# A change to a kernel

A Trainium2 kernel in raw Bass. Each change is traced through the code before it is run; then its result is given, and at the end why.

## The inputs

From the reference program:

~~~python
kernel_name = 'mk_dlrm_tower_d1_rec_b0c5f4'
~~~

The reference program's inputs, by name, type and shape:

~~~text
dense_ctx: float32 [1024, 16]
ids: int32 [1024, 5]
tbl_0: float32 [1000, 1024]
tbl_1: float32 [1000, 1024]
tbl_2: float32 [10000, 1024]
tbl_3: float32 [1000, 1024]
tbl_4: float32 [10000, 1024]
W_top1: float32 [4112, 512]
b_top1: float32 [512]
W_top2: float32 [512, 256]
b_top2: float32 [256]
W_top3: float32 [256, 1]
L0_rec_W0: float32 [10, 1024, 1024]
L0_rec_b0: float32 [10, 1024]
L0_rec_G0w: float32 [4, 1024, 4]
L0_rec_G0b: float32 [4, 4]
L0_rec_Gs0w: float32 [1024, 10]
L0_rec_Gs0b: float32 [10]
L0_rec_W1: float32 [10, 1024, 1024]
L0_rec_b1: float32 [10, 1024]
L0_rec_G1w: float32 [4, 1024, 4]
L0_rec_G1b: float32 [4, 4]
~~~

## The kernel

This version passes the check below. Parts that the changes do not touch are left out, as marked.

~~~python
from contextlib import ExitStack
import numpy as np
import concourse.bass as bass
from concourse import mybir
B, D, T, NE = 1024, 1024, 4, 10
P = 128
HALVES, N = 2, 512
KT = D // P
NBT = N // P
EXPERTS = (8, 9, 0, 1, 2, 3, 4, 5, 6, 7)
DENSE = 16
TOP1, TOP2 = 512, 256
MT1, MT2 = TOP1 // P, TOP2 // P
STEP = 2 * KT
NG = T
LOGIT_ROWS = 66
ONES_ROW = 32
U_SH0, U_T0, U_SH1, U_DENSE = 0, STEP, STEP * (T + 1), STEP * (T + 2)
U_T1 = U_DENSE + 2
U_T1N = U_T1 + STEP
HALF_UNITS = U_T1N + (T - 1) * (STEP + MT1) + MT1
EUNITS = 2 * STEP * (T + 1)
HALF_STEPS = 2 * (T + 1) + T
GATED = 2 * T + 1
PAIRS = 8 * (T + 1) + 8 * T
BCASTS = 2 + 6 * T + 4 * T
GATE_LOADS = 16 + 32 * 2 * T
DENSE_COLS = TOP1 // 2 + N
Q4 = 4
ROWSETS = 5 * NBT
RAW = 4
def build(nc, ids, dense_t, tbl_0, tbl_1, tbl_2, tbl_3, tbl_4, w0, w1, w_top, w_dense, w_top2, w_top3,
          b0, b1, b_top1, b_top2, gs_w, g_w, g_b, comb_s, comb_t, gs_b, ident_in, out):
    f32, f32r, i32 = mybir.dt.float32, mybir.dt.float32r, mybir.dt.int32
    ALU, ACT, AX = mybir.AluOpType, mybir.ActivationFunctionType, mybir.AxisListType
    tables = (tbl_0, tbl_1, tbl_2, tbl_3, tbl_4)
    ctx = ExitStack()
    with ctx:
        def sb(name, shape, dt=f32):
            return ctx.enter_context(nc.sbuf_tensor(name, shape, dt))
        def bank(name):
            return ctx.enter_context(nc.psum_tensor(name, [P, N], f32))
        def sem(name):
            return ctx.enter_context(nc.semaphore(name))
        slots = sb("slots", [P, 5 * KT, N])
        act_hi = sb("act_hi", [P, KT, N], f32r)
        act_lo = sb("act_lo", [P, KT, N], f32r)
        eo_sh = sb("eo_sh", [P, 2 * KT, N])
# ... lines 49 to 57 left out
        gate_t = gw[0:12, :, :].rearrange("p k n -> p (k n)")[:, 0:N]
        comb = sb("comb", [ONES_ROW + 1, NE + NG])
        comb_sh, comb_tk = comb[:, 0:NE], comb[:, NE:]
        lg = sb("lg", [P, NBT, NE])
        small = sb("small", [P, 2 * NBT + 2])
        mx, rs, warm = small[:, 0:NBT], small[:, NBT:2 * NBT], small[:, 2 * NBT:]
        gsh = sb("gsh", [P, NBT, NE])
        g6 = sb("g6", [P, NBT, 6])
        g12 = sb("g12", [P, NBT, LOGIT_ROWS], f32r)
        pick = sb("pick", [12, 6], f32r)
        ident = prod[:, 0, 0:P]
        ident_r = sb("ident_r", [P, P], f32r)
        idx = sb("idx", [P, ROWSETS * HALVES * Q4], i32)
        bias0 = sb("bias0", [P, NE * KT])
        bias1 = sb("bias1", [P, NE * KT])
        tower_c = sb("tower_c", [P, MT1 + 2 * MT2])
        bias_t1, bias_t2, w3 = tower_c[:, 0:MT1], tower_c[:, MT1:MT1 + MT2], tower_c[:, MT1 + MT2:]
        main = [bank(f"main{i}") for i in range(2)]
        gps = [bank(f"gps{i}") for i in range(2)]
        top = [bank(f"top{i}") for i in range(MT1)]
        consts_in = sem("consts_in")
        idx_in = sem("idx_in")
        raw_in = [sem(f"raw_in{i}") for i in range(RAW)]
        dctx_in = [sem(f"dctx_in{i}") for i in range(2)]
        gw_in = sem("gw_in")
        ident_rdy = sem("ident_rdy")
        x_in = [sem(f"x_in{i}") for i in range(2)]
        idx_rdy = sem("idx_rdy")
        y_out = sem("y_out")
        hi_split = sem("hi_split")
        lo_split = sem("lo_split")
        act_hi_rdy = sem("act_hi_rdy")
        act_lo_rdy = sem("act_lo_rdy")
        act_free = sem("act_free")
        unit_done = sem("unit_done")
        evac_done = sem("evac_done")
        x_done = sem("x_done")
        pair_done = sem("pair_done")
        sh_done = sem("sh_done")
        gw_rdy = sem("gw_rdy")
        gw_step = sem("gw_step")
# ... lines 99 to 108 left out
        chain = sem("chain")
        h1_rdy = sem("h1_rdy")
        t2_done = sem("t2_done")
        h2_rdy = sem("h2_rdy")
        y_done = sem("y_done")
        y_rdy = sem("y_rdy")
        pre_rdy = sem("pre_rdy")
        block = ctx.enter_context(nc.Block())
        def rows(g):
            return (4, g) if g < NBT else (g // NBT - 1, g % NBT)
        def stage(g):
            return eo_b[:, 2 * (g % 2):2 * (g % 2) + 2, :].rearrange("p a (s n) -> p (a s) n", s=2)
        def places(h):
            return h * HALF_UNITS, h * (HALF_UNITS + 2)
        def steps(h):
            return h * HALF_STEPS, h * (HALF_STEPS + 1)
        @block.sync
        def _(sp):
            def unit(src, i, slot, U, parts=P, cols=KT * P):
                if not isinstance(U, int) or U >= RAW:
                    sp.wait_ge(hi_split, U - RAW + 1)
                    sp.wait_ge(lo_split, U - RAW + 1)
                sp.dma_start(raw[0:parts, slot, 0:cols],
                             src[bass.ds(i, 1), 0:parts, :].rearrange("a p n -> p (a n)"))\
                    .then_inc(raw_in[slot], 16)
            def stream(src, first, count, U, off, start=0):
                with sp.Fori(start, count // RAW) as i:
                    for c in range(RAW):
                        unit(src, first + i * RAW + c, (off + c) % RAW, U + i * RAW + c)
            def gate_load(g, q):
                sp.wait_ge(gw_rdy, q)
                sp.wait_ge(lt_done, q)
                sp.dma_start(gw_raw[:, 0:KT * NG], g_w[bass.ds(g, 1), :, :].rearrange("a p n -> p (a n)"))\
                    .then_inc(gw_in, 16)
                sp.dma_start(comb_tk[ONES_ROW:ONES_ROW + 1, :], g_b[bass.ds(g, 1), :]).then_inc(gw_in, 16)
            def top2(h, U):
                for d in range(2):
                    unit(w_top2, d, (U + d) % RAW, U + d, cols=2 * TOP2)
            def gated_stream(src, first, U, off, g, q, start=0):
                stream(src, first, STEP // 2, U, off, start)
                gate_load(g, q)
                stream(src, first + STEP // 2, STEP // 2, U + STEP // 2, off)
            for q in range(Q4):
                sp.dma_start(idx[q * 32:(q + 1) * 32, :], ids).then_inc(idx_in, 16)
            sp.dma_start(ident, ident_in).then_inc(ident_rdy, 16)
            sp.dma_start(gw_raw[:, :], gs_w).then_inc(gw_in, 16)
            for h in range(HALVES):
                (first, base), gated = places(h), h * GATED
                if h == 0:
                    for c in range(RAW):
                        unit(w0, c, c, c)
                gated_stream(w0, 0, first, first % RAW, 0, gated + 1, start=1 if h == 0 else 0)
                if h:
                    top2(h - 1, first + STEP)
                with sp.Fori(0, T) as t:
                    gated_stream(w0, STEP + t * STEP, base + U_T0 + t * STEP, 0, t + 1, gated + 2 + t)
                stream(w1, 0, STEP, base + U_SH1, 0)
                for d in range(2):
                    slot = (U_DENSE + d) % RAW
                    unit(w_dense, d, slot, base + U_DENSE + d, parts=DENSE, cols=TOP1 // 2)
                    sp.dma_start(raw[0:DENSE, slot, TOP1 // 2:DENSE_COLS], dense_t[:, h * N:(h + 1) * N])\
                        .then_inc(dctx_in[d], 16)
                off = U_T1 % RAW
                gated_stream(w1, STEP, base + U_T1, off, T + 1, gated + T + 2)
                with sp.Fori(0, T - 2) as t:
                    gated_stream(w1, 2 * STEP + t * STEP, base + U_T1N + t * (STEP + MT1), off, T + 2 + t,
                                 gated + T + 3 + t)
                    stream(w_top, t * MT1, MT1, base + U_T1N + STEP + t * (STEP + MT1), off)
                late = base + U_T1N + (T - 2) * (STEP + MT1)
                stream(w1, STEP * T, STEP // 2, late, off)
                if h + 1 < HALVES:
                    sp.wait_ge(gw_rdy, gated + GATED)
                    sp.dma_start(gw_raw[:, :], gs_w).then_inc(gw_in, 16)
                stream(w1, STEP * T + STEP // 2, STEP // 2, late + STEP // 2, off)
                stream(w_top, (T - 2) * MT1, MT1, late + STEP, off)
                stream(w_top, (T - 1) * MT1, MT1, late + STEP + MT1, off)
            top2(HALVES - 1, late + STEP + 2 * MT1)
        @block.gpsimd
        def _(pool):
            pool.wait_ge(idx_rdy, Q4)
            for h in range(HALVES):
                if h:
                    pool.wait_ge(pair_done, h * PAIRS)
                for g in range(ROWSETS):
                    t, bt = rows(g)
                    if g >= 2:
                        pool.wait_ge(x_done, h * ROWSETS + g - 1)
                    for s in range(Q4):
                        c = ((t * HALVES + h) * NBT + bt) * Q4 + s
                        pool.indirect_dma_start(
                            stage(g)[:, s, :], None, tables[t].rearrange("v (q n) -> (v q) n", q=Q4),
                            bass.IndirectOffsetOnAxis(ap=idx[:, c:c + 1], axis=0)).then_inc(x_in[g % 2], 16)
        @block.tensor
        def _(pe):
            def three(dst, lhs_hi, lhs_lo, rhs_hi, rhs_lo, start, stop):
                nc.tensor.matmul(dst, lhs_hi, rhs_hi, start=start, stop=False)
                nc.tensor.matmul(dst, lhs_hi, rhs_lo, start=False, stop=False)
                return nc.tensor.matmul(dst, lhs_lo, rhs_hi, start=False, stop=stop)
            def unit(dst, slot, U, S=None, last=False, start=True, stop=True, between=None):
                pe.wait_ge(hi_split, U + 1)
                pe.wait_ge(lo_split, U + 1)
                for k in range(KT):
                    if S is not None:
                        pe.wait_ge(act_hi_rdy, S * KT + k + 1)
                        pe.wait_ge(act_lo_rdy, S * KT + k + 1)
                    w = slice(k * P, (k + 1) * P)
                    mm = three(dst[:, :], w_hi[:, slot, w], w_lo[:, slot, w], act_hi[:, k, :], act_lo[:, k, :],
                               start and k == 0, stop and k == KT - 1)
                    if k == KT - 1:
                        mm.then_inc(unit_done, 1)
                    elif last:
                        mm.then_inc(act_free, 1)
                    if between:
                        between(k)
            def expert(u, U, E, **more):
                if not isinstance(E, int) or E >= 2:
                    pe.wait_ge(evac_done, E - 1)
                unit(main[u % 2], u % 2, U, **more)
            def logits(Q):
                def emit(k):
                    if k == 0:
                        pe.wait_ge(gw_rdy, Q + 1)
                        if not isinstance(Q, int) or Q:
                            pe.wait_ge(gt_evac, Q)
                    nc.tensor.matmul(gps[0][0:LOGIT_ROWS, :], gw[:, k, :], act_hi[:, k, :],
                                     start=(k == 0), stop=False, skip_group_check=True)
                    mm = nc.tensor.matmul(gps[0][0:LOGIT_ROWS, :], gw[:, k, :], act_lo[:, k, :],
                                          start=False, stop=(k == KT - 1), skip_group_check=True)
                    if k == KT - 1:
                        mm.then_inc(logit_done, 1)
                return emit
            def turn_logits(Q, R, shared):
                adder, n = (comb_sh, NE) if shared else (comb_tk, NG)
                def emit(k):
                    if k != 3:
                        return
                    pe.wait_ge(logit_evac, Q + 1)
                    pe.wait_ge(gw_in, shared if shared else gate_row(Q))
                    if not isinstance(R, int) or R:
                        pe.wait_ge(gb_rdy, R)
                    for bt in range(NBT):
                        mm = nc.tensor.matmul(gps[1][:, bt * n:(bt + 1) * n],
                                              logit_t[:, bt * P:(bt + 1) * P], adder, start=True, stop=True)
                    mm.then_inc(lt_done, 1)
                return emit
            def gate_row(Q):
                return gate_in_base[0] + Q * 32
            gate_in_base = [0]
            def turn_gates(Q):
                pe.wait_ge(g12_rdy, Q + 1)
                for bt in range(NBT):
                    mm = nc.tensor.matmul(gps[0][0:LOGIT_ROWS, bt * P:(bt + 1) * P], g12[:, bt, :], ident_r[:, :],
                                          start=True, stop=True)
                mm.then_inc(gt_done, 1)
            def broadcast(Q, R, order, places):
                def emit(k):
                    for n in [i for i, at in enumerate(places) if at == k]:
                        if n == 0:
                            pe.wait_ge(gt_evac, Q + 1)
                        if n >= 2:
                            pe.wait_ge(gb_rdy, R + n - 1)
                        j = order[n]
                        nc.tensor.matmul(gps[1 - n % 2][:, :], pick[:, j:j + 1].broadcast_to([12, P]),
                                         gate_t, start=True, stop=True).then_inc(bc_done, 1)
                return emit
# ... lines 274 to 279 left out
                def third(k):
                    if k == 1:
                        turn_gates(Q)
                    bc(k)
# ... lines 284 to 291 left out
            def tower(U, S, stop=False):
                for m in range(MT1):
                    unit(top[m], m % 2, U + m, S=S if m == 0 else None, last=(m == MT1 - 1),
                         start=False, stop=stop)
            def tower2(h, U, S, banks):
                for d in range(2):
                    pe.wait_ge(hi_split, U + d + 1)
                    pe.wait_ge(lo_split, U + d + 1)
                    for c in range(2):
                        k = 2 * d + c
                        pe.wait_ge(act_hi_rdy, S * KT + 2 * (k + 1))
                        pe.wait_ge(act_lo_rdy, S * KT + 2 * (k + 1))
                        for m in range(MT2):
                            w = slice((c * MT2 + m) * P, (c * MT2 + m + 1) * P)
                            mm = three(banks[m][:, :], w_hi[:, d, w], w_lo[:, d, w], act_hi[:, k, :], act_lo[:, k, :],
                                       k == 0, k == MT1 - 1)
                            if k == MT1 - 1 and m == 0:
                                mm.then_inc(t2_done, 1)
                    mm.then_inc(unit_done, 1)
                for k in range(MT2):
                    pe.wait_ge(h2_rdy, h * MT2 + k + 1)
                    mm = nc.tensor.matmul(banks[2][0:1, :], w3[:, k:k + 1], eo_b[:, k, :],
                                          start=(k == 0), stop=(k == MT2 - 1))
                    if k == 0:
                        mm.then_inc(act_free, KT - 1)
                mm.then_inc(y_done, 1)
            pe.wait_ge(pre_rdy, 1)
            for h in range(HALVES):
                (first, u0), (sf, s0), e0, q0, r0 = places(h), steps(h), h * EUNITS, h * GATED, h * BCASTS
                gate_in_base[0] = h * GATE_LOADS + 16 - q0 * 32
                gated_step(first, e0, sf, q0, r0, [4, 5], shared=h * GATE_LOADS + 16)
                if h:
                    tower2(h - 1, first + STEP, s0, top)
                with pe.Fori(0, T) as t:
                    gated_step(u0 + U_T0 + t * STEP, e0 + STEP + t * STEP, s0 + 1 + t, q0 + 1 + t, r0 + 2 + t * 6,
                               [4, 0, 2, 3, 5, 1])
                u, e = u0 + U_SH1, e0 + (T + 1) * STEP
                expert(0, u, e, S=s0 + T + 1)
                expert(1, u + 1, e + 1)
                with pe.Fori(0, 6) as i:
# ... lines 332 to 335 left out
                if h:
                    pe.wait_ge(y_rdy, h)
                for d in range(2):
                    U = u0 + U_DENSE + d
                    pe.wait_ge(hi_split, U + 1)
                    pe.wait_ge(lo_split, U + 1)
                    for c in range(2):
                        w = slice(c * P, (c + 1) * P)
                        mm = three(top[2 * d + c][:, :], w_hi[0:DENSE, d, w], w_lo[0:DENSE, d, w],
                                   w_hi[0:DENSE, d, TOP1 // 2:DENSE_COLS], w_lo[0:DENSE, d, TOP1 // 2:DENSE_COLS], True, False)
                    mm.then_inc(unit_done, 1)
                own = [0, 2, 3, 1]
                e, s, q, r = e + STEP, s0 + T + 2, q0 + T + 1, r0 + 2 + 6 * T
# ... lines 349 to 357 left out
                tower(u + STEP + MT1, s + 2, stop=True)
            pe.wait_ge(evac_done, HALVES * EUNITS)
            tower2(HALVES - 1, u + STEP + 2 * MT1, s + 3, main + gps)
        @block.scalar
        def _(act):
            def split_hi(slot, rawslot, turn, parts=P, cols=KT * P):
                act.wait_ge(raw_in[rawslot], turn * 16 + 16)
                nc.scalar.activation(w_hi[0:parts, slot, 0:cols], raw[0:parts, rawslot, 0:cols], ACT.Copy)\
                    .then_inc(hi_split, 1)
            def evacuate(src, dst, bias):
                nc.scalar.activation(dst, src, ACT.Relu, bias=bias).then_inc(evac_done, 1)
            def hand_over(S, chunk, ks, U):
                for k in ks:
                    if not isinstance(S, int) or S:
                        if k < KT - 1:
                            act.wait_ge(act_free, (S - 1) * (KT - 1) + k + 1)
                        else:
                            act.wait_ge(unit_done, U)
                    nc.scalar.activation(act_hi[:, bass.ds(k, 1), :], slots[:, bass.ds(chunk + k, 1), :],
                                         ACT.Copy).then_inc(act_hi_rdy, 1)
            def gate_copies(R, first, last, order, Pb):
                for n in range(first, last):
                    act.wait_ge(bc_done, R + n + 1)
                    if n == first > 0:
                        act.wait_ge(pair_done, Pb)
                    nc.scalar.activation(gate_b[:, order[n], :], gps[1 - n % 2][:, :], ACT.Copy).then_inc(gb_rdy, 1)
            def gate_slot(j, Q, R, rows_, order, Pb):
# ... lines 385 to 393 left out
                if j == 2:
                    act.wait_ge(gt_done, Q + 1)
                    if not isinstance(R, int) or R:
                        act.wait_ge(bc_done, R)
                    nc.scalar.activation(gate_t, gps[0][0:12, :], ACT.Copy).then_inc(gt_evac, 1)
                    if not isinstance(Pb, int) or Pb > 8:
                        act.wait_ge(pair_done, Pb - 4)
                    gate_copies(R, 0, n, order, Pb)
                if j == 3:
                    gate_copies(R, n, len(order), order, Pb)
            def step(U, V, off, dest, bias, gates=None):
                for j in range(1, STEP - 1):
                    if j == 1 and gates:
                        gate_slot(0, *gates)
                    act.wait_ge(unit_done, U + j)
                    split_hi((j + 1) % 2, (off + j + 1) % RAW, V + (off + j + 1) // RAW)
                    dest_wait(dest, j - 1)
                    evacuate(main[(j - 1) % 2][:, :], dest(j - 1), bias(j - 1))
                    if gates:
                        gate_slot(j, *gates)
            def dest_wait(dest, u):
                if u in dest.waits:
                    for s_, v in dest.waits[u]:
                        act.wait_ge(s_, v)
            def shared_dest(waits):
                def dest(u):
                    return eo_sh[:, u, :]
                dest.waits = waits
                return dest
            def task_dest(t, S, Pb):
                def dest(u):
                    if u < KT:
                        return slots[:, bass.ds(t * KT + u, 1), :]
                    return eo_b[:, bass.ds(u % 4, 1), :]
                dest.waits = {
                    0: [(act_lo_rdy, (S + 1) * KT)],
                    KT: [(pair_done, Pb)],
                    KT + 4: [(pair_done, Pb + 5)],
                    KT + 6: [(pair_done, Pb + 6)],
                }
                return dest
            def biases(tile, first):
                return lambda u: tile[:, bass.ds(first + u, 1)]
            def change(U, V, off, dest, bias, S, chunk, shared=None):
                act.wait_ge(unit_done, U - 1)
                split_hi(0, off % RAW, V)
# ... lines 440 to 447 left out
                act.wait_ge(unit_done, U)
                dest_wait(dest, STEP - 1)
                evacuate(main[1][:, :], dest(STEP - 1), bias(STEP - 1))
                split_hi(1, (off + 1) % RAW, V + (off + 1) // RAW)
                if shared:
                    act.wait_ge(sh_done, shared + 3)
                    hand_over(S, chunk, (6, 7), U)
            def first_step_out(h, U, dest, bias, S):
                V, off = U // RAW, U % RAW
                act.wait_ge(unit_done, U - 1)
                split_hi(0, off, V)
                evacuate(main[0][:, :], dest(STEP - 2), bias(STEP - 2))
                act.wait_ge(x_done, (h + 1) * ROWSETS)
                if h == 0:
                    hand_over(S, 0, range(KT), U)
                else:
                    first_outputs(h - 1, S - 1, top)
                act.wait_ge(unit_done, U)
                split_hi(1, off + 1, V)
                evacuate(main[1][:, :], dest(STEP - 1), bias(STEP - 1))
                if h == 0:
                    return
                V, off = (U + 2) // RAW, (U + 2) % RAW
                act.wait_ge(unit_done, U + 1)
                split_hi(0, off, V)
                second_outputs(h - 1, U, top)
                split_hi(1, off + 1, V)
                for k in range(KT):
                    nc.scalar.activation(act_hi[:, k, :], slots[:, k, :], ACT.Copy).then_inc(act_hi_rdy, 1)
                result(h - 1, top)
            def first_sums(h):
                act.wait_ge(pair_done, (h + 1) * PAIRS)
                for m in range(MT1):
                    act.wait_ge(unit_done, places(h + 1)[0] + (2 if h else 0) - MT1 + m + 1)
                    nc.scalar.activation(gate_b[:, m, :], top[m][:, :], ACT.Relu, bias=bias_t1[:, m:m + 1])\
                        .then_inc(h1_rdy, 1)
            def first_outputs(h, S, banks):
                for k in range(MT1):
                    act.wait_ge(h1_rdy, h * MT1 + k + 1)
                    act.wait_ge(act_free, (S - 1) * (KT - 1) + k + 1)
                    nc.scalar.activation(act_hi[:, k, :], gate_b[:, k, :], ACT.Copy).then_inc(act_hi_rdy, 2)
            def second_outputs(h, U, banks):
                for m in range(MT2):
                    if m == 0:
                        act.wait_ge(t2_done, h + 1)
                    else:
                        act.wait_ge(unit_done, U + 2)
                    nc.scalar.activation(eo_b[:, m, :], banks[m][:, :], ACT.Relu, bias=bias_t2[:, m:m + 1])\
                        .then_inc(h2_rdy, 1)
            def result(h, banks):
                act.wait_ge(y_done, h + 1)
                act.wait_ge(lt_done, (h + 1) * GATED + (h + 1 < HALVES))
                nc.scalar.activation(logit_t[0:1, :], banks[2][0:1, :], ACT.Copy).then_inc(y_rdy, 1)
                act.wait_ge(y_rdy, h + 1)
                act.dma_start(out[h:h + 1, :], logit_t[0:1, :]).then_inc(y_out, 16)
                act.wait_ge(y_out, 16 * (h + 1))
            def tower_slots(U, V, off, S, chunk, needs=None, last=False):
                for j in (1, 2):
                    act.wait_ge(unit_done, U + j)
                    split_hi((j + 1) % 2, (off + j + 1) % RAW, V + (off + j + 1) // RAW)
                act.wait_ge(unit_done, U + 3)
                split_hi(0, off, V + 1)
                if last:
                    return
                if needs:
                    act.wait_ge(*needs)
                hand_over(S, chunk, range(KT), U + 4)
                act.wait_ge(unit_done, U + 4)
                split_hi(1, (off + 1) % RAW, V + 1 + (off + 1) // RAW)
            for dst, src in ((bias0, b0), (bias1, b1), (bias_t1, b_top1), (bias_t2, b_top2), (w3, w_top3)):
                act.dma_start(dst[:, :], src).then_inc(consts_in, 16)
            act.dma_start(comb_sh[0:ONES_ROW, :], comb_s).then_inc(consts_in, 16)
            act.dma_start(comb_sh[ONES_ROW:ONES_ROW + 1, :], gs_b).then_inc(consts_in, 16)
            act.dma_start(comb_tk[0:ONES_ROW, :], comb_t).then_inc(consts_in, 16)
            act.wait_ge(chain, 4)
            nc.scalar.activation(warm[:, 1:2], warm[:, 0:1], ACT.Exp)
            split_hi(0, 0, 0)
            split_hi(1, 1, 0)
            act.wait_ge(x_done, NBT)
            hand_over(0, 4 * KT, range(KT), 0)
            act.wait_ge(pre_rdy, 1)
            act.wait_ge(consts_in, 16 * 8)
            for h in range(HALVES):
                (first, u0), (sf, s0), q0, r0, p0 = places(h), steps(h), h * GATED, h * BCASTS, h * PAIRS
                v0 = u0 // RAW
                dest, bias = shared_dest({0: [(pair_done, p0)]} if h else {}), biases(bias0, 0)
                step(first, first // RAW, first % RAW, dest, bias, (q0, r0, 2 * NE, [4, 5], p0))
                first_step_out(h, first + STEP, dest, bias, s0 + 1)
                def task0(t, shared=None):
                    U, V = u0 + U_T0 + t * STEP, (u0 + U_T0) // RAW + t * (STEP // RAW)
                    S, Pb = s0 + 1 + t, p0 + 8 + t * 8
                    dest, bias = task_dest(t, S, Pb), biases(bias0, STEP + t * STEP)
                    step(U, V, 0, dest, bias, (q0 + 1 + t, r0 + 2 + t * 6, 2 * NG, [4, 0, 2, 3, 5, 1], Pb))
                    change(U + STEP, V + STEP // RAW, 0, dest, bias, S + 1, (t + 1) * KT, shared=shared)
# ... lines 542 to 544 left out
                U, S = u0 + U_SH1, s0 + T + 1
                V = U // RAW
# ... lines 547 to 570 left out
                def task1(n, last=False):
                    t, Sn, Pn, Ut, Vt = n + 1, S + 1 + n * 2, Pb + 8 + n * 8, Un + n * both, Vn + n * (both // RAW)
                    dest, bias = task_dest(t, Sn, Pn), biases(bias1, STEP + t * STEP)
                    step(Ut, Vt, off, dest, bias, (Q + 1 + n, R + 4 + n * 4, 2 * NG, own, Pn))
                    change(Ut + STEP, Vt + STEP // RAW, off, dest, bias, Sn + 1, (t - 1) * KT)
                    tower_slots(Ut + STEP, Vt + STEP // RAW, off, Sn + 2, (t if last else t + 1) * KT,
                                needs=(pair_done, Pn + 8) if last else None)
                with act.Fori(0, T - 2) as n:
                    task1(n)
                task1(T - 2, last=True)
                U = Un + (T - 1) * both
                if h + 1 < HALVES:
                    tower_slots(U, U // RAW, off, steps(h + 1)[0], 4 * KT,
                                needs=(x_done, (h + 1) * ROWSETS + NBT))
                    first_sums(h)
            tower_slots(U, U // RAW, off, None, None, last=True)
            first_sums(HALVES - 1)
            S, U = s0 + HALF_STEPS, U + MT1
            first_outputs(HALVES - 1, S, main + gps)
            act.wait_ge(unit_done, U)
            split_hi(1, (off + 1) % RAW, U // RAW + (off + 1) // RAW)
            second_outputs(HALVES - 1, U, main + gps)
            result(HALVES - 1, main + gps)
        @block.vector
        def _(dve):
            class Count:
                start, n = 0, 0
            links = Count()
            def link(ins):
                links.n += 1
                ins.then_inc(chain, 1)
                return links.start + links.n
            def after(value):
                dve.wait_ge(chain, value)
            def split_lo(U, slot, rawslot, turn, parts=P, cols=KT * P):
                dve.wait_ge(raw_in[rawslot], turn * 16 + 16)
                dve.wait_ge(hi_split, U + 1)
                nc.vector.tensor_tensor(w_lo[0:parts, slot, 0:cols], raw[0:parts, rawslot, 0:cols],
                                        w_hi[0:parts, slot, 0:cols], ALU.subtract).then_inc(lo_split, 1)
            def hand_over(S, chunk, ks):
                for k in ks:
                    dve.wait_ge(act_hi_rdy, S * KT + k + 1)
                    nc.vector.tensor_tensor(act_lo[:, bass.ds(k, 1), :], slots[:, bass.ds(chunk + k, 1), :],
                                            act_hi[:, bass.ds(k, 1), :], ALU.subtract).then_inc(act_lo_rdy, 1)
            def split_gates(q_in, Q, n, R):
                dve.wait_ge(gw_in, q_in)
                if not isinstance(Q, int) or Q:
                    dve.wait_ge(logit_done, Q)
                    dve.wait_ge(gb_rdy, R)
                src = gw_raw[:, 0:KT * n].rearrange("p (k n) -> p k n", k=KT)
                nc.vector.tensor_copy(gw[:, :, 0:n], src).then_inc(gw_step, 1)
                dve.wait_ge(gw_step, Q + 1)
                nc.vector.tensor_tensor(gw[:, :, n:2 * n], src, gw[:, :, 0:n], ALU.subtract).then_inc(gw_rdy, 1)
            def softmax(Q, n, shared_at=None):
                t = slice(0, n)
                dve.wait_ge(lt_done, Q + 1)
                ps = gps[1][:, 0:NBT * n].rearrange("p (b n) -> p b n", b=NBT)
                after(link(nc.vector.tensor_reduce(mx[:, :], ps, AX.X, ALU.max)))
                nc.vector.tensor_tensor(lg[:, :, t], ps, mx[:, :, None].broadcast_to([P, NBT, n]),
                                        ALU.subtract).then_inc(shift_rdy, 1)
                dve.wait_ge(exp_rdy, Q + 1)
                after(link(nc.vector.tensor_reduce(mx[:, :], lg[:, :, t], AX.X, ALU.add)))
                after(link(nc.vector.reciprocal(rs[:, :], mx[:, :])))
# ... lines 634 to 645 left out
            def gate(j):
                return gate_b[:, j:j + 1, :].broadcast_to([P, 2, N])
            def gating(kind, t, E, R, Pb, shb=None):
# ... lines 649 to 651 left out
                def pair(first, p):
                    return slots[:, bass.ds(first * KT + 2 * p, 2), :]
                def sh(x, p):
                    return eo_sh[:, x * KT + 2 * p:x * KT + 2 * p + 2, :]
                def out_of_psum(u):
                    dve.wait_ge(evac_done, E + u + 2)
                def mul(dst, src, j, name, needs):
                    dve.wait_ge(gb_rdy, R + order.index(j) + 1)
                    for n in needs:
                        wait(n)
                    seen[name] = (chain, link(nc.vector.tensor_tensor(dst, src, gate(j), ALU.mult)))
                def add(dst, x, needs, name, signal=None):
                    for n in needs:
                        wait(n)
                    ins = nc.vector.tensor_tensor(dst, dst, x, ALU.add)
                    if signal is None:
                        signal = (chain, link(ins))
                    else:
                        ins.then_inc(signal[0], 1)
                    seen[name] = signal
                def wait(name):
                    if name in seen:
                        dve.wait_ge(*seen[name])
                if not isinstance(Pb, int) or Pb:
                    seen["tmp read"] = (pair_done, Pb)
                def a_ops(p):
                    done = (pair_done, Pb + p + 1)
                    if kind == "shared":
                        def first():
                            out_of_psum(2 * p)
                            dve.wait_ge(gb_rdy, R + 1)
                            nc.vector.tensor_tensor(pair(4, p), sh(0, p), gate(4), ALU.mult).then_inc(pair_done, 1)
                        return [first]
                    a = pair(t, p)
# ... lines 686 to 702 left out
                def b_ops(p):
                    done = (pair_done, Pb + 5 + p)
                    def gated_first(then):
                        dve.wait_ge(pair_done, Pb + p + 1)
                        then()
                    if kind == "shared":
                        return [lambda: (out_of_psum(KT + 2 * p), mul(tmp, sh(1, p), 5, "sh", ["tmp read"])),
                                lambda: gated_first(lambda: add(pair(4, p), tmp, ["sh"], "tmp read", done))]
                    b = eo_b[:, 2 * (p % 2):2 * (p % 2) + 2, :]
                    own = lambda: gated_first(lambda: add(pair(t, p), b, ["own"], "own done", done))
                    if kind == "layer1":
                        return [lambda: (out_of_psum(KT + 2 * p), mul(b, b, 1, "own", [])), own]
                    return [lambda: (out_of_psum(KT + 2 * p), mul(tmp, b, 5, "sh", ["tmp read"])),
                            lambda: add(pair(4, p), tmp, ["sh"], "tmp read", (sh_done, shb + p + 1)),
                            lambda: mul(b, b, 1, "own", ["sh"]), own]
                return a_ops, b_ops
            def transpose_rows(h, g):
                t, bt = rows(g)
                before = h * (ROWSETS // 2) + g // 2
                dve.wait_ge(x_in[g % 2], 16 * Q4 * (before + 1))
                for s in range(Q4):
                    at = bt * P + s * 32
                    ins = nc.vector.transpose(slots[:, t * KT:(t + 1) * KT, at:at + 32], stage(g)[:, s, :])
                ins.then_inc(x_done, 1)
            def run(ops):
                for op in ops:
                    op()
            def step(U, V, off, ops=None, gates=None, split=None, plan=None, late=(), x=None):
                sets = iter(range(NBT, ROWSETS))
                queue = []
                if plan:
                    for p in range(4):
# ... lines 735 to 756 left out
            def change(U, V, off, S, chunk, ops, shared=False):
                split_lo(U, 0, off, V)
                b2, b3 = ops[1](2), ops[1](3)
                if shared:
                    hand_over(S, chunk, range(0, 6))
                    run(b3[:2])
                    hand_over(S, chunk, (6, 7))
                    split_lo(U + 1, 1, off + 1, V)
                    return b2[2:] + b3[2:]
                hand_over(S, chunk, range(KT))
                split_lo(U + 1, 1, off + 1, V)
                run(b2 + b3)
            def tower_slots(U, V, off, S, chunk, last=False, x=None):
                for j in (1, 2):
                    split_lo(U + j + 1, (j + 1) % 2, (off + j + 1) % RAW, V + (off + j + 1) // RAW)
                    if x is not None:
                        transpose_rows(x, 2 * j - 2)
                        transpose_rows(x, 2 * j - 1)
                split_lo(U + 4, 0, off, V + 1)
                if not last:
                    hand_over(S, chunk, range(KT))
                    split_lo(U + 5, 1, (off + 1) % RAW, V + 1 + (off + 1) // RAW)
            def first_outputs(S):
                for k in range(MT1):
                    dve.wait_ge(act_hi_rdy, S * KT + 2 * (k + 1))
                    nc.vector.tensor_tensor(act_lo[:, k, :], gate_b[:, k, :], act_hi[:, k, :], ALU.subtract)\
                        .then_inc(act_lo_rdy, 2)
            def loop_links(i, per):
                begun = links.start + links.n
                links.start, links.n = begun + i * per, 0
                return begun
            def end_links(begun, turns, per):
                assert links.n == per, (links.n, per)
                links.start, links.n = begun + turns * per, 0
            nc.vector.memset(gw[:, :, :].bitcast(f32), 0.0).then_inc(chain, 1)
            nc.vector.memset(logit_t[:, :], 1.0).then_inc(chain, 1)
            nc.vector.memset(g6[:, :, :], 0.0).then_inc(chain, 1)
            nc.vector.memset(warm[:, :], 0.0).then_inc(chain, 1)
            nc.vector.memset(g12[:, :, :].bitcast(f32), 0.0).then_inc(chain, 1)
            links.n = 5
            after(5)
            dve.wait_ge(idx_in, 16 * Q4)
            for q in range(Q4):
                part = idx[q * 32:(q + 1) * 32, :]
                nc.vector.tensor_scalar(part, part, float(Q4), float(q), ALU.mult, ALU.add).then_inc(idx_rdy, 1)
            dve.wait_ge(ident_rdy, 16)
            after(link(nc.vector.tensor_tensor(pick[:, :], prod[0:12, 0, 0:6], prod[0:12, 0, 6:12], ALU.add)))
            nc.vector.tensor_copy(ident_r[:, :], ident).then_inc(pre_rdy, 1)
            dve.wait_ge(pre_rdy, 1)
            split_gates(16, 0, NE, 0)
            split_lo(0, 0, 0, 0)
            split_lo(1, 1, 1, 0)
            for g in range(NBT):
                transpose_rows(0, g)
            hand_over(0, 4 * KT, range(KT))
            plan0 = [3, 3, 3, 3, 4, 3, 3, 3, 4, 3, 2, 2]
            plan0_last = plan0[:10] + [3, 3]
            for h in range(HALVES):
                (first, u0), (sf, s0), e0, q0, r0, p0 = \
                    places(h), steps(h), h * EUNITS, h * GATED, h * BCASTS, h * PAIRS
                gin = h * GATE_LOADS + 16
                ops = gating("shared", 4, e0, r0, p0)
                step(first, first // RAW, first % RAW, ops, (q0, NE), (gin + 32, q0 + 1, NG, r0 + 2), x=h)
                U = first + STEP
                if h == 0:
                    change(U, U // RAW, U % RAW, s0 + 1, 0, ops)
                else:
# ... lines 824 to 828 left out
                def task0(t, plan, last=False):
                    U, V = u0 + U_T0 + t * STEP, (u0 + U_T0) // RAW + t * (STEP // RAW)
                    ops = gating("layer0", t, e0 + STEP + t * STEP, r0 + 2 + t * 6, p0 + 8 + t * 8,
                                 h * 4 * T + t * 4)
                    step(U, V, 0, ops, (q0 + 1 + t, NG, t * 2), (gin + 64 + t * 32, q0 + 2 + t, NG, r0 + 8 + t * 6),
                         plan)
                    return change(U + STEP, V + STEP // RAW, 0, s0 + 2 + t, (t + 1) * KT, ops, shared=last)
# ... lines 836 to 840 left out
                U = u0 + U_SH1
                step(U, U // RAW, 0, late=left)
                D0, U, off = u0 + U_DENSE, u0 + U_T1, U_T1 % RAW
                V, S = U // RAW, s0 + T + 2
                dve.wait_ge(dctx_in[0], 16 * (h + 1))
                split_lo(D0, 0, 0, D0 // RAW, parts=DENSE, cols=DENSE_COLS)
                hand_over(S, 0, range(KT))
                dve.wait_ge(dctx_in[1], 16 * (h + 1))
                split_lo(D0 + 1, 1, 1, D0 // RAW, parts=DENSE, cols=DENSE_COLS)
                split_lo(U, 0, off, V)
# ... lines 851 to 857 left out
                def task1(n, split, last=False):
                    t, Sn, Ut, Vt = n + 1, S + 1 + n * 2, Un + n * both, Vn + n * (both // RAW)
                    ops = gating("layer1", t, E + STEP + n * STEP, R + 4 + n * 4, Pb + 8 + n * 8)
                    step(Ut, Vt, off, ops, (Q + 1 + n, NG), split)
                    change(Ut + STEP, Vt + STEP // RAW, off, Sn + 1, (t - 1) * KT, ops)
                    tower_slots(Ut + STEP, Vt + STEP // RAW, off, Sn + 2, (t if last else t + 1) * KT)
# ... lines 864 to 870 left out
                U = Un + (T - 1) * both
# ... lines 872 to 879 left out
def _quarters(w):
    e, _, n = w.shape
    return w.reshape(e, Q4, KT, 32, n).transpose(0, 2, 1, 3, 4).reshape(e, D, n)
def _units(w, strips):
    e, k, _ = w.shape
    return np.ascontiguousarray(
        w.reshape(e, k // P, P, strips, P).transpose(0, 3, 2, 1, 4).reshape(e * strips, P, k))
def kernel(dense_ctx, ids, tbl_0, tbl_1, tbl_2, tbl_3, tbl_4, W_top1, b_top1, W_top2, b_top2, W_top3,
# ... lines 888 to 890 left out
    from concourse.bass_utils import run_bass_kernel_spmd as run
    a = {k: np.asarray(v) for k, v in locals().items() if k not in ("bacc", "run")}
    order = list(EXPERTS)
    def kt_cols(w):
        k, n = w.shape
        return np.ascontiguousarray(w.reshape(k // P, P, n).transpose(1, 0, 2).reshape(P, -1))
    def per_part(v):
        return np.ascontiguousarray(v.reshape(-1, P).T)
    def combine(n):
        c = np.zeros((ONES_ROW, n), np.float32)
        c[np.arange(2 * n), np.arange(2 * n) % n] = 1.0
        return c
    w_top1 = a["W_top1"]
    laid = {
        "ids": np.ascontiguousarray(a["ids"].T.reshape(ROWSETS * HALVES * Q4, 32).T),
        "dense_t": np.ascontiguousarray(a["dense_ctx"].T),
        "tbl_0": a["tbl_0"], "tbl_1": a["tbl_1"], "tbl_2": a["tbl_2"], "tbl_3": a["tbl_3"], "tbl_4": a["tbl_4"],
        "w0": _units(_quarters(a["L0_rec_W0"][order]), KT),
        "w1": _units(a["L0_rec_W1"][order], KT),
        "w_top": _units(w_top1[:T * D].reshape(T, D, TOP1), MT1),
        "w_dense": np.ascontiguousarray(w_top1[T * D:].reshape(DENSE, 2, TOP1 // 2).transpose(1, 0, 2)),
        "w_top2": np.ascontiguousarray(
            a["W_top2"].reshape(2, 2, P, TOP2).transpose(0, 2, 1, 3).reshape(2, P, 2 * TOP2)),
        "w_top3": per_part(a["W_top3"]),
        "b0": per_part(a["L0_rec_b0"][order]), "b1": per_part(a["L0_rec_b1"][order]),
        "b_top1": per_part(a["b_top1"]), "b_top2": per_part(a["b_top2"]),
        "gs_w": kt_cols(_quarters(a["L0_rec_Gs0w"][None])[0]),
# ... lines 918 to 924 left out
    args = {n: nc.dram_tensor(f"in_{n}", v.shape, mybir.dt.from_np(v.dtype), kind="ExternalInput").ap()
            for n, v in laid.items()}
    y = nc.dram_tensor("y", (HALVES, N), mybir.dt.float32, kind="ExternalOutput").ap()
# ... lines 928 to 931 left out
~~~

## The check

Each version is built for the chip and then run in the instruction-level simulator with its race detector on. The run must end, and the outputs must be finite and agree with the reference within bounds. A version can fail by a data race, a semaphore race, a deadlock, NaN or inf, wrong values, a read of memory that it has not written, or a refusal by the build. The simulator fills memory that was never written with NaN and refuses most reads of bytes that still belong to an earlier tile.

## Change 1, to the kernel above

~~~diff
--- before.py
+++ after.py
@@ -28,6 +28,7 @@
 DENSE_COLS = TOP1 // 2 + N
 Q4 = 4
 ROWSETS = 5 * NBT
+IDX = NBT + (ROWSETS * HALVES - NBT) * Q4
 RAW = 4
 def build(nc, ids, dense_t, tbl_0, tbl_1, tbl_2, tbl_3, tbl_4, w0, w1, w_top, w_dense, w_top2, w_top3,
           b0, b1, b_top1, b_top2, gs_w, g_w, g_b, comb_s, comb_t, gs_b, ident_in, out):
@@ -67,7 +68,7 @@
         pick = sb("pick", [12, 6], f32r)
         ident = prod[:, 0, 0:P]
         ident_r = sb("ident_r", [P, P], f32r)
-        idx = sb("idx", [P, ROWSETS * HALVES * Q4], i32)
+        idx = sb("idx", [P, IDX], i32)
         bias0 = sb("bias0", [P, NE * KT])
         bias1 = sb("bias1", [P, NE * KT])
         tower_c = sb("tower_c", [P, MT1 + 2 * MT2])
@@ -83,6 +84,10 @@
         ident_rdy = sem("ident_rdy")
         x_in = [sem(f"x_in{i}") for i in range(2)]
         idx_rdy = sem("idx_rdy")
+        x0_in = [sem(f"x0_in{i}") for i in range(NBT)]
+        x0_even = sem("x0_even")
+        x0_odd = sem("x0_odd")
+        x0_turned = sem("x0_turned")
         y_out = sem("y_out")
         hi_split = sem("hi_split")
         lo_split = sem("lo_split")
@@ -118,6 +123,14 @@
             return (4, g) if g < NBT else (g // NBT - 1, g % NBT)
         def stage(g):
             return eo_b[:, 2 * (g % 2):2 * (g % 2) + 2, :].rearrange("p a (s n) -> p (a s) n", s=2)
+        def set_no(h, g):
+            return h * ROWSETS + g - NBT
+        whole = [eo_sh[:, 2 * i:2 * i + 2, :].rearrange("p a n -> p (a n)") for i in range(NBT)]
+        ordered = [eo_sh[:, KT + 2 * i:KT + 2 * i + 2, :].rearrange("p a n -> p (a n)") for i in range(NBT)]
+        def by_order(i):
+            return (ordered[i].rearrange("p (k q c) -> p k q c", k=KT, q=Q4),
+                    whole[i].rearrange("p (q k c) -> p k q c", q=Q4, k=KT))
+        x0_bank = [main[0], gps[0], main[1], gps[1]] + top
         def places(h):
             return h * HALF_UNITS, h * (HALF_UNITS + 2)
         def steps(h):
@@ -148,8 +161,7 @@
                 stream(src, first, STEP // 2, U, off, start)
                 gate_load(g, q)
                 stream(src, first + STEP // 2, STEP // 2, U + STEP // 2, off)
-            for q in range(Q4):
-                sp.dma_start(idx[q * 32:(q + 1) * 32, :], ids).then_inc(idx_in, 16)
+            sp.dma_start(idx[:, :], ids).then_inc(idx_in, 16)
             sp.dma_start(ident, ident_in).then_inc(ident_rdy, 16)
             sp.dma_start(gw_raw[:, :], gs_w).then_inc(gw_in, 16)
             for h in range(HALVES):
@@ -185,16 +197,20 @@
             top2(HALVES - 1, late + STEP + 2 * MT1)
         @block.gpsimd
         def _(pool):
+            pool.wait_ge(idx_in, 16)
+            for bt in range(NBT):
+                pool.indirect_dma_start(whole[bt], None, tbl_4, bass.IndirectOffsetOnAxis(ap=idx[:, bt:bt + 1], axis=0))\
+                    .then_inc(x0_in[bt], 16)
             pool.wait_ge(idx_rdy, Q4)
             for h in range(HALVES):
                 if h:
                     pool.wait_ge(pair_done, h * PAIRS)
-                for g in range(ROWSETS):
+                for g in range(0 if h else NBT, ROWSETS):
                     t, bt = rows(g)
-                    if g >= 2:
-                        pool.wait_ge(x_done, h * ROWSETS + g - 1)
+                    if set_no(h, g) >= 2 and g >= 2:
+                        pool.wait_ge(x_done, set_no(h, g) - 1)
                     for s in range(Q4):
-                        c = ((t * HALVES + h) * NBT + bt) * Q4 + s
+                        c = NBT + ((t * HALVES + (h if t < T else 0)) * NBT + bt) * Q4 + s
                         pool.indirect_dma_start(
                             stage(g)[:, s, :], None, tables[t].rearrange("v (q n) -> (v q) n", q=Q4),
                             bass.IndirectOffsetOnAxis(ap=idx[:, c:c + 1], axis=0)).then_inc(x_in[g % 2], 16)
@@ -315,7 +331,16 @@
                     if k == 0:
                         mm.then_inc(act_free, KT - 1)
                 mm.then_inc(y_done, 1)
+            pe.wait_ge(ident_rdy, 16)
+            for bt in range(NBT):
+                pe.wait_ge(x0_odd if bt % 2 else x0_even, bt // 2 + 1)
+                for k in range(KT):
+                    mm = nc.tensor.transpose(x0_bank[k][:, bt * P:(bt + 1) * P], ordered[bt][:, k * P:(k + 1) * P], ident)
+                    if bt == NBT - 1:
+                        mm.then_inc(x0_turned, 1)
             pe.wait_ge(pre_rdy, 1)
+            pe.wait_ge(act_hi_rdy, 2)
+            pe.wait_ge(act_lo_rdy, 2)
             for h in range(HALVES):
                 (first, u0), (sf, s0), e0, q0, r0 = places(h), steps(h), h * EUNITS, h * GATED, h * BCASTS
                 gate_in_base[0] = h * GATE_LOADS + 16 - q0 * 32
@@ -522,9 +547,13 @@
             act.wait_ge(chain, 4)
             nc.scalar.activation(warm[:, 1:2], warm[:, 0:1], ACT.Exp)
             split_hi(0, 0, 0)
+            for i in (1, 3):
+                act.wait_ge(x0_in[i], 16)
+                nc.scalar.activation(*by_order(i), ACT.Copy).then_inc(x0_odd, 1)
             split_hi(1, 1, 0)
-            act.wait_ge(x_done, NBT)
-            hand_over(0, 4 * KT, range(KT), 0)
+            for k in range(KT):
+                act.wait_ge(x0_turned, k + 1)
+                nc.scalar.activation(act_hi[:, k, :], x0_bank[k][:, :], ACT.Copy).then_inc(act_hi_rdy, 1)
             act.wait_ge(pre_rdy, 1)
             act.wait_ge(consts_in, 16 * 8)
             for h in range(HALVES):
@@ -581,7 +610,7 @@
                 U = Un + (T - 1) * both
                 if h + 1 < HALVES:
                     tower_slots(U, U // RAW, off, steps(h + 1)[0], 4 * KT,
-                                needs=(x_done, (h + 1) * ROWSETS + NBT))
+                                needs=(x_done, set_no(h + 1, NBT)))
                     first_sums(h)
             tower_slots(U, U // RAW, off, None, None, last=True)
             first_sums(HALVES - 1)
@@ -718,8 +747,7 @@
                 return a_ops, b_ops
             def transpose_rows(h, g):
                 t, bt = rows(g)
-                before = h * (ROWSETS // 2) + g // 2
-                dve.wait_ge(x_in[g % 2], 16 * Q4 * (before + 1))
+                dve.wait_ge(x_in[g % 2], 16 * Q4 * (set_no(h, g) // 2 + 1))
                 for s in range(Q4):
                     at = bt * P + s * 32
                     ins = nc.vector.transpose(slots[:, t * KT:(t + 1) * KT, at:at + 32], stage(g)[:, s, :])
@@ -795,20 +823,26 @@
             nc.vector.memset(g12[:, :, :].bitcast(f32), 0.0).then_inc(chain, 1)
             links.n = 5
             after(5)
-            dve.wait_ge(idx_in, 16 * Q4)
+            dve.wait_ge(idx_in, 16)
             for q in range(Q4):
-                part = idx[q * 32:(q + 1) * 32, :]
+                part = idx[q * 32:(q + 1) * 32, NBT:]
                 nc.vector.tensor_scalar(part, part, float(Q4), float(q), ALU.mult, ALU.add).then_inc(idx_rdy, 1)
+            def put_in_order(i):
+                dve.wait_ge(x0_in[i], 16)
+                nc.vector.tensor_copy(*by_order(i)).then_inc(x0_even, 1)
+            put_in_order(0)
             dve.wait_ge(ident_rdy, 16)
             after(link(nc.vector.tensor_tensor(pick[:, :], prod[0:12, 0, 0:6], prod[0:12, 0, 6:12], ALU.add)))
             nc.vector.tensor_copy(ident_r[:, :], ident).then_inc(pre_rdy, 1)
             dve.wait_ge(pre_rdy, 1)
+            put_in_order(2)
             split_gates(16, 0, NE, 0)
             split_lo(0, 0, 0, 0)
             split_lo(1, 1, 1, 0)
-            for g in range(NBT):
-                transpose_rows(0, g)
-            hand_over(0, 4 * KT, range(KT))
+            for k in range(KT):
+                dve.wait_ge(act_hi_rdy, k + 1)
+                nc.vector.tensor_tensor(act_lo[:, k, :], x0_bank[k][:, :], act_hi[:, k, :], ALU.subtract)\
+                    .then_inc(act_lo_rdy, 1)
             plan0 = [3, 3, 3, 3, 4, 3, 3, 3, 4, 3, 2, 2]
             plan0_last = plan0[:10] + [3, 3]
             for h in range(HALVES):
@@ -900,9 +934,11 @@
         c = np.zeros((ONES_ROW, n), np.float32)
         c[np.arange(2 * n), np.arange(2 * n) % n] = 1.0
         return c
+    by_table = a["ids"].T
+    quarter_ids = np.concatenate([by_table[:T].reshape(-1, 32), by_table[T, N:].reshape(-1, 32)]).T
     w_top1 = a["W_top1"]
     laid = {
-        "ids": np.ascontiguousarray(a["ids"].T.reshape(ROWSETS * HALVES * Q4, 32).T),
+        "ids": np.concatenate([by_table[T, :N].reshape(NBT, P).T, np.tile(quarter_ids, (Q4, 1))], axis=1),
         "dense_t": np.ascontiguousarray(a["dense_ctx"].T),
         "tbl_0": a["tbl_0"], "tbl_1": a["tbl_1"], "tbl_2": a["tbl_2"], "tbl_3": a["tbl_3"], "tbl_4": a["tbl_4"],
         "w0": _units(_quarters(a["L0_rec_W0"][order]), KT),
~~~

### Trace

1. Hunks in order.
 - `IDX` = 4 + (40-4)*4 = 148, and `idx` becomes [128, 148].
 - New semaphores: `x0_in` (four), `x0_even`, `x0_odd`, `x0_turned`.
 - New views: `whole` (eo_sh units 0-7), `ordered` (eo_sh units 8-15), `by_order`, `x0_bank` (all eight PSUM banks), and `set_no`.
 - SP: one `ids` load in place of four, so `idx_in` ends at 16.
 - Pool: four whole-row gathers from `tbl_4`. Half 0 then starts at set g=4. The `x_done` wait and column `c` are renumbered.
 - PE: 32 transposes at the front, then waits for two of each of `act_hi_rdy` and `act_lo_rdy`.
 - ACT: reorders row blocks 1 and 3, hands the input over from PSUM, and loses `wait_ge(x_done, NBT)`. The `needs` of the last `tower_slots` is renumbered.
 - DVE: `x_in` wait renumbered, `idx` scaling restricted to columns 4 on, blocks 0 and 2 reordered, the four prologue `transpose_rows` removed, `act_lo` made from PSUM.
 - Host: new `ids` layout.

2. Index columns. The host gives 4 columns of whole ids, then 4*1024/32 = 128, then 512/32 = 16, which is 148. For t=3, h=1, bt=3, s=3, c = 4 + 127 = 131. For t=4, h=1, c runs from 4 + 32*4 = 132 to 147. Half 0 of table 4 is not requested through this path, because g starts at NBT. All columns are in range. DVE scales `idx[..., NBT:]` while the Pool gathers read columns 0-3, which are disjoint bytes; the Pool's own `idx_in` 16 wait precedes its gathers.

3. Feature order. `whole` as (q k c) is copied into (k q c). `_quarters` moves weight row q*256 + k*32 + c to k*128 + q*32 + c, the same permutation. The copies read and write SBUF with three free dimensions on ACT and DVE. Values agree.

4. Who writes before PE reads? Block 0: `x0_in[0]` reaches 16, DVE copies, `x0_even` = 1; PE waits for 1. Block 1: ACT raises `x0_odd` to 1. Block 2: `x0_even` = 2. Block 3: `x0_odd` = 2. Each of these semaphores has one incrementing engine, and each gather has its own semaphore. `ident` is covered by `pe.wait_ge(ident_rdy, 16)`. It is an fp32 transpose of fp32 data into an fp32 bank, out [128, 128], which is TensorE's legal target.

5. Are the banks read while PE writes? `x0_turned` rises only with the last row block's transpose into bank k, and ACT waits k+1. The Trainium skill's TensorE page states that matmuls complete in program order, so k+1 means bank k holds all four blocks. DVE reads bank k after `act_hi_rdy` k+1, that is, after ACT has left it. Four transposes packed into one bank do not accumulate, so bits cleared by a later one harm nothing, as the skill's PSUM page says of exactly such packing.

6. Reuse of these banks. Unit 0 writes main[0] (k=0), and logits may write gps[0] (k=1). PE first waits for `act_hi_rdy` and `act_lo_rdy` of 2, so both readers have left. Unit 0 itself waits up to 8 of each before its last chunk. main[1] follows in unit 1. gps[1] is written by `turn_logits`, whose caller `gated_step` is partly left out; its `logit_evac` wait needs a logits result, which is raised only at k = 7 after all the chunks. The top banks come much later. This closes.

7. `eo_sh` as scratch: the first evacuation into `eo_sh[:, 0, :]` follows unit 0, which follows all transposes and hence every reorder. No overlap.

8. `x_in` counts. `set_no(0, 4)` = 0, waits 64 on x_in[0]; g=5 gives 1, waits 64 on x_in[1]; g=19 gives 15, waits 8*64. Half 1, g=0: 16, waits 9*64. Half 0 supplied 8 sets per parity. Correct. The Pool's reuse wait for g=6 is `x_done` >= 1, which is set g=4 having left the same stage. For g=19 it is 14. Correct.

9. The removed DVE loop took four `x_done` increments away. Which `x_done` waits remain? The last `tower_slots` now asks `set_no(1, 4)` = 20: 16 from half 0 and 4 from half 1, consistent. Another wait is in `first_step_out`: `act.wait_ge(x_done, (h + 1) * ROWSETS)`. The diff has no hunk there. At h=0 it asks for 20.

10. How high can `x_done` be at that point? The only increment is `ins.then_inc(x_done, 1)` in `transpose_rows`, one per set. Before the change it was 4 from the prologue plus at most 16 from the first `step` (`sets = iter(range(NBT, ROWSETS))`), exactly 20. Now the prologue gives 0, so the first step can bring it to 16 at most, although part of `step` is left out.

11. Could half 1's sets supply the missing four? DVE reaches them only after half 0. Its next action is `change(U, U // RAW, U % RAW, s0 + 1, 0, ops)`, whose `hand_over` with S=1 waits for `act_hi_rdy` >= 9. ACT raises that to 9 only in `hand_over(S, 0, range(KT), U)`, placed after the `x_done` wait. Pool's half 1 sets also wait for `pair_done` of PAIRS = 72, which needs all of half 0's gating. PE waits for the same `act_hi_rdy` 9 at step 1. So ACT waits on DVE and DVE on ACT for ever. The half 1 call would ask for 40 where the total is 36.

12. Does anything fail sooner? Prologue waits form no cycle: DVE's `put_in_order(2)` needs only a gather, ACT's copies likewise, and PE needs both. `idx_rdy` still gets 4. `chain` counts are untouched. Nothing added has an operand illegal for its engine.

13. Weighing: data layout, bank reuse and renumbered counts close in the printed lines. The unaltered `x_done` wait of 20 against 16 possible increments is certain on every schedule and stops ACT at the end of the first expert step. The forecast is a hang.

Verdict before the run: it deadlocks (chance of passing: 3 in 100).

### Result

The version deadlocked.

~~~text
DeadlockException: Deadlock detected!
simulate(): machine quiescent with 13 timeline(s) still parked — deadlock:
  Core 0: ACT waits for DVE, DVE waits for ACT.
  The program has branches, so an instruction said to be still to come may never run.
  Core 0: ACT is stuck at I-6649 (EventSemaphore, just before kernel.py:401): x_done (Sem128) is 16 and must be >= 20. DVE I-11704 (StreamTranspose, kernel.py:753) would add 1, but comes 779 instructions after I-9959, where DVE is stuck; 19 more instructions would add to it.
  Core 0: DVE is stuck at I-9959 (TensorTensor, kernel.py:642): act_hi_rdy (Sem123) is 8 and must be >= 9. ACT I-6650 (Activation, kernel.py:401) would add 1, but comes 1 instruction after I-66
~~~

## Trying a fix

Step 11 found this fault: the unrenumbered wait in `first_step_out` holds ACT at `x_done` 16, must be >= 20, while DVE's `hand_over` holds at `act_hi_rdy` 8, must be >= 9. The repair must count completed sets, 16 then 36, which `set_no(h + 1, 0)` gives. The message is cut.

~~~diff
--- before.py
+++ after.py
@@ -483,5 +483,5 @@
                 split_hi(0, off, V)
                 evacuate(main[0][:, :], dest(STEP - 2), bias(STEP - 2))
-                act.wait_ge(x_done, (h + 1) * ROWSETS)
+                act.wait_ge(x_done, set_no(h + 1, 0))
                 if h == 0:
                     hand_over(S, 0, range(KT), U)
~~~

The wait asks for 16 at h=0 and 36 at h=1, exactly the increments of the sets transposed by then, so ACT reaches its handover and DVE gets its ninth `act_hi_rdy`. The other printed `x_done` waits already use `set_no`. The remaining risk is a fault behind the stall, in half 1 or in left-out lines that may still count the old way; the printed buffer reuse looks ordered, so a pass is likely. Chance of passing: 88 in 100.

The patched version passed the check.

The pass confirms that the one changed threshold cures the fault: ACT waits for all the sets that DVE transposes, and the handover from PSUM stays. It adds no order and gives up no part of the change. The later-half value, 36, ran in the same pass and was not tested alone. No other printed `x_done` wait needs mending. The pass holds in the simulator; the patched version was not run on a chip.

## Why change 1 failed

The rule comes from the code: a threshold must not exceed the increments that can happen before it. Before the change the prologue's `transpose_rows(0, g)` calls made up the first four of the `ROWSETS` increments in half 0, so a multiple of `ROWSETS` was always within reach. A chip would hang too, since the Trainium skill's page on debugging hangs names an unsatisfiable semaphore wait as a usual cause (not run).

The trace in hindsight. The forecast was right. Steps 9 to 11 decided it. Step 11 overstates one point: "DVE reaches them only after half 0". ACT's `needs=(x_done, set_no(h + 1, NBT))` stands inside half 0's iteration and asks for 20, so four sets of half 1 must be transposed before that iteration ends. They still follow the stuck `hand_over`, so the finding holds. Step 10's 16 and step 6's use of `gps[1]` leaned partly on left-out lines; the message settles the 16. The pass of the patched version settles the index, bank and reorder doubts in the simulator only.

To carry over. When a change takes producers of a counting semaphore away, list every wait on that semaphore, touched by the diff or not, and recount the increments possible before each.
